# Moving the down-projection weight preparation one pipeline step later in the first FFN's prologue

A Trainium2 kernel in raw Bass, reviewed for correctness before it was run.

## The reference

~~~python
import numpy as np
import jax
import jax.numpy as jnp
def _softmax(x, axis=-1):
    return jax.nn.softmax(x, axis=axis)
def _gelu(x):
    return jax.nn.gelu(x, approximate=True)
def _silu(x):
    return jax.nn.silu(x)
def _sigmoid(x):
    return jax.nn.sigmoid(x)
def _layernorm(x, axis=-1, eps=1e-05):
    m = jnp.mean(x, axis=axis, keepdims=True)
    v = jnp.var(x, axis=axis, keepdims=True)
    return (x - m) / jnp.sqrt(v + eps)
def _scatter_add(tgt, idx, src, axis=0):
    return tgt.at[idx].add(src)
def _segment_sum(src, seg, n):
    return jax.ops.segment_sum(src, seg, n)
kernel_name = 'mk_macaron_d1_jaxref_r4_7bb860'
def setup_inputs(seed: int=0):
    np.random.seed(seed)
    _w = jnp.asarray
    def _L0_attn_setup():
        import jax, jax.numpy as jnp
        import numpy as np
        D_MODEL = 256
        N_HEAD = 16
        SEQ = 512
        BATCH = 2
        key = jax.random.key(seed)
        x = jax.random.normal(key, (BATCH, SEQ, D_MODEL), dtype=jnp.float32)
        return {'x': x}
    _L0_attn_in = _L0_attn_setup()
    def _L0_ffn_setup():
        import jax, jax.numpy as jnp
        import numpy as np
        BLOCK = 16
        _GRID = jnp.array([0.0, 0.5, 1.0, 1.5, 2.0, 3.0, 4.0, 6.0], dtype=jnp.float32)
        _MID = jnp.array([0.25, 0.75, 1.25, 1.75, 2.5, 3.5, 5.0], dtype=jnp.float32)
        def fp4_quant_dequant(x):
            shape = x.shape
            xb = x.reshape(shape[:-1] + (shape[-1] // BLOCK, BLOCK))
            scale = jnp.max(jnp.abs(xb), axis=-1, keepdims=True) / 6.0
            scale = jnp.maximum(scale, jnp.float32(1e-12))
            xn = xb / scale
            idx = jnp.searchsorted(_MID, jnp.abs(xn))
            q = _GRID[idx] * jnp.sign(xn) * scale
            return q.reshape(shape)
        def fp4_linear(x, w):
            xq = fp4_quant_dequant(x)
            wq = fp4_quant_dequant(w)
            return jnp.einsum('bsk,nk->bsn', xq, wq)
        key = jax.random.key(seed)
        k1, k2, k3, k4 = jax.random.split(key, 4)
        H, I = (256, 704)
        x = jax.random.normal(k1, (4, 1024, H), dtype=jnp.float32)
        w_gate = jax.random.normal(k2, (I, H), dtype=jnp.float32) * 0.02
        w_up = jax.random.normal(k3, (I, H), dtype=jnp.float32) * 0.02
        w_down = jax.random.normal(k4, (H, I), dtype=jnp.float32) * 0.02
        return {'x': x, 'w_gate': w_gate, 'w_up': w_up, 'w_down': w_down}
    _L0_ffn_in = _L0_ffn_setup()
    _d = {'L0_attn_x': _L0_attn_in['x'], 'L0_ffn_w_gate': _L0_ffn_in['w_gate'], 'L0_ffn_w_up': _L0_ffn_in['w_up'], 'L0_ffn_w_down': _L0_ffn_in['w_down']}
    _x0 = _d['L0_attn_x']
    _d['L0_attn_x'] = jax.random.normal(jax.random.fold_in(jax.random.key(seed), 1), (16, 512, 256), dtype=_x0.dtype)
    del _x0
    return _d
def reference(L0_attn_x, L0_ffn_w_gate, L0_ffn_w_up, L0_ffn_w_down):
    def _L0_attn_ref(x):
        import jax, jax.numpy as jnp
        import numpy as np
        D_MODEL = 256
        N_HEAD = 16
        SEQ = 512
        BATCH = 2
        B, S, D = x.shape
        H = N_HEAD
        hd = D // H
        qkv = x.reshape(B, S, H, hd).transpose(0, 2, 1, 3)
        q = k = v = qkv
        w = jnp.einsum('bhqd,bhkd->bhqk', q, k) / jnp.sqrt(jnp.asarray(hd, x.dtype))
        causal = jnp.tril(jnp.ones((S, S), dtype=bool))
        mask_value = jnp.finfo(w.dtype).min
        w = jnp.where(causal[None, None, :, :], w, mask_value)
        w = jax.nn.softmax(w, axis=-1)
        out = jnp.einsum('bhqk,bhkd->bhqd', w, v)
        return out.transpose(0, 2, 1, 3).reshape(B, S, D)
    def _L0_ffn_ref(x, w_gate, w_up, w_down):
        import jax, jax.numpy as jnp
        import numpy as np
        BLOCK = 16
        _GRID = jnp.array([0.0, 0.5, 1.0, 1.5, 2.0, 3.0, 4.0, 6.0], dtype=jnp.float32)
        _MID = jnp.array([0.25, 0.75, 1.25, 1.75, 2.5, 3.5, 5.0], dtype=jnp.float32)
        def fp4_quant_dequant(x):
            shape = x.shape
            xb = x.reshape(shape[:-1] + (shape[-1] // BLOCK, BLOCK))
            scale = jnp.max(jnp.abs(xb), axis=-1, keepdims=True) / 6.0
            scale = jnp.maximum(scale, jnp.float32(1e-12))
            xn = xb / scale
            idx = jnp.searchsorted(_MID, jnp.abs(xn))
            q = _GRID[idx] * jnp.sign(xn) * scale
            return q.reshape(shape)
        def fp4_linear(x, w):
            xq = fp4_quant_dequant(x)
            wq = fp4_quant_dequant(w)
            return jnp.einsum('bsk,nk->bsn', xq, wq)
        gate = fp4_linear(x, w_gate)
        y = fp4_linear(x, w_up)
        h = jax.nn.silu(gate) * y
        return fp4_linear(h, w_down)
    x = L0_attn_x
    x = x + 0.5 * _L0_ffn_ref(_layernorm(x, axis=-1), L0_ffn_w_gate, L0_ffn_w_up, L0_ffn_w_down)
    x = x + _L0_attn_ref(_layernorm(x, axis=-1))
    x = x + 0.5 * _L0_ffn_ref(_layernorm(x, axis=-1), L0_ffn_w_gate, L0_ffn_w_up, L0_ffn_w_down)
    return x
_drawn_inputs = setup_inputs
def setup_inputs(seed=0):
    import zlib
    import numpy as np
    out = dict(_drawn_inputs(seed))
    spreads = {}
    factors = {}
    for name, (base, spread) in spreads.items():
        noise = np.random.default_rng([zlib.crc32(name.encode()), seed]).standard_normal(out[name].shape)
        drawn = base * np.exp(spread * noise) if base else spread * noise
        out[name] = jnp.asarray(drawn.astype(out[name].dtype))
    for name, factor in factors.items():
        out[name] = (out[name] * factor).astype(out[name].dtype)
    return out
~~~

## The kernel before

This version passed the check below.

Parts that the change does not touch are left out, as marked.

~~~python
from contextlib import ExitStack
import numpy as np
import concourse.bass as bass
from concourse import mybir
F32 = mybir.dt.float32
F32R = mybir.dt.float32r
BF16 = mybir.dt.bfloat16
ALU = mybir.AluOpType
ACT = mybir.ActivationFunctionType
AX_X = mybir.AxisListType.X
ds = bass.ds
P = 128
BLK = 16
MAGIC = float(2.0 ** 22)
NUDGE = 1.0 + 2.0 ** -21
TINY = 1e-12
EPS = 1e-5
def macaron_kernel(nc, x_dram, wg_dram, wu_dram, wd_dram, out_dram):
    B, S, D = x_dram.shape
    I = wg_dram.shape[0]
    NT = B * S // P
    NPAIR = NT // 2
    KD = D // P
    NI = -(-I // P)
    IR = I - (NI - 1) * P
    HALF = I // 2
    XB, HB = D // BLK, I // BLK
    assert KD == 2 and NI == 6 and IR == 64 and HALF <= 512
    HD = 16
    H = D // HD
    TPS = S // P
    GH = 4
    NG = H // GH
    NGRP = B * NG
    assert TPS == 4 and NG == 4
    A_AT, B_AT, C_AT = (0, 1, 6), (2, 3, 5), (4, 7)
    ctx = ExitStack()
    with ctx:
        def sb(name, shape, dt=F32):
            return ctx.enter_context(nc.sbuf_tensor(name, shape, dt))
        def sem(name):
            return ctx.enter_context(nc.semaphore(name))
        duo = [ctx.enter_context(nc.psum_tensor(f"duo{i}", [P, 2, 512], F32)) for i in range(3)]
        bank = [duo[2][:, 0, :], duo[2][:, 1, :]]
        bank += [ctx.enter_context(nc.psum_tensor(f"bank{i}", [P, 512], F32))[:, :] for i in (6, 7)]
# ... lines 46 to 62 left out
        ARENA = 21504
# ... lines 64 to 86 left out
        silu = cv([2, HALF])
        y_sb = cv([2 * D])
        h_at = cv.at
        h = cv([2, 2, I])
        h_max, h_den, h_rs, h_ns = (cv([2, HB]) for _ in range(4))
        hn_at = cv.at
        h_n, h_y = cv([2, I]), cv([2, I])
        hq_at = cv.at
        h_q = cv([2, 2, I])
        h_mag, h_code = cv([2, I], BF16), cv([2, I], BF16)
        GUW = NI * D
        DW = KD * I
        WCOLS = [GUW, GUW, DW]
        WOFF = [0, GUW, 2 * GUW]
        w_src = cv([2 * GUW + DW])
        w_max, w_den, w_rs, w_ns = (cv([3, GUW // BLK]) for _ in range(4))
        gd_mag, gd_code = cv([GUW], BF16), cv([GUW], BF16)
        gd_n, u_n = Carve(hq_at)([GUW]), Carve(h_at)([GUW])
        cv = Carve(hn_at)
        u_mag, u_code = cv([GUW], BF16), cv([GUW], BF16)
        cv = Carve()
        vext = cv([2, TPS, H, 32])
        ltok = cv([2, TPS, GH, P], BF16)
        a_res = cv([TPS, GH, HD])
        LT = cv([NG, GH, S], BF16)
        RT = cv([NG, GH, S], BF16)
        prob = [cv([GH, S - kt * P]) for kt in range(TPS)]
        oT = cv([S])
        rsum = cv([TPS, GH])
        ctxo = cv([2, TPS, GH, HD])
        const_ready = sem("const_ready")
        passed = sem("passed")
        w_loaded = [sem(f"w_loaded_{k}") for k in ("gate", "up", "down")]
        wsem = {k: sem("w_" + k) for k in ("cleared", "max", "den", "rs", "ns", "n", "mag", "y", "code",
                                            "quant", "turned", "hi", "lo")}
        x_loaded = [sem("x_loaded0"), sem("x_loaded1")]
        stored = [sem("stored0"), sem("stored1")]
        NAMES = ("ln_bn", "ln_stats", "ln_var", "ln_pow", "ln_nt", "ln_rstd", "ln_centred", "ln_done",
                 "x_max", "x_den", "x_rs", "x_ns", "x_norm", "x_mag", "x_y", "x_code", "x_quant",
                 "x_turned", "xT_hi", "xT_lo", "gu", "silu", "h_mul",
                 "h_max", "h_den", "h_rs", "h_ns", "h_norm", "h_mag", "h_y", "h_code", "h_quant",
                 "h_turned", "hT_hi", "hT_lo", "y", "y_read", "x_added")
        ffn_sem = [{k: sem(f"f{f}_{k}") for k in NAMES} for f in range(2)]
        ANAMES = ("ln_bn", "ln_stats", "ln_var", "ln_pow", "ln_nt", "ln_rstd", "ln_done",
                  "ones", "part_a", "res_a", "part_b", "part_c", "copies", "l_turned", "l_copied",
                  "scores", "probs", "mask", "pv", "o_copied", "o_turned", "rsum", "ctx", "x_added")
        at = {k: sem("a_" + k) for k in ANAMES}
        r_loaded = [sem("r_loaded0"), sem("r_loaded1")]
        self_p = sem("self_p")
        def at_least(eng, s, v):
            if not (isinstance(v, int) and v <= 0):
                eng.wait_ge(s, v)
        def apart(eng):
            eng.sem_inc(passed, 1)
        def blocks(v):
            return v.rearrange("p (n b) -> p n b", b=BLK)
        def per_block(v, n):
            return v.rearrange("p (n b) -> p n b", b=1).broadcast_to([P, n, BLK])
        class Step:
            def __init__(self, j, u, first=None):
                self.j, self.u, self.s = j, u, 2 * j + u
                self.least = self.s if first is None else first
            def has(self, lag, n):
                return not isinstance(self.s, int) or 0 <= self.s - lag < n
            def half(self, k):
                return self.j + (self.u + k) // 2
        LAG = 3
        def run_steps(eng, step):
            for s in range(2, 4):
                step(Step(s // 2, s % 2))
            with eng.Fori(2, NPAIR // 2 - 1) as j:
                for u in range(2):
                    step(Step(j, u))
            for s in range(NPAIR - 2, NPAIR + LAG):
                step(Step(s // 2, s % 2))
        def wrows(v, n):
            return v.rearrange("p (t k) -> p t k", t=n)
        w_gu = [wrows(w_src[:, WOFF[i]:WOFF[i] + GUW], NI) for i in range(2)]
        w_dn = wrows(w_src[:, WOFF[2]:WOFF[2] + DW], KD)
        TURNS = []
        for i in range(2):
            for k in range(KD):
                TURNS.append((i, k, 0, 4))
                TURNS.append((i, k, 4, NI))
        for k in range(NI):
            TURNS.append((2, k, 0, KD))
        GATE, UP, DOWN = ([m for m, turn in enumerate(TURNS) if turn[0] == i] for i in range(3))
        DOWN_BANKS = 3
        def w_bank(m):
            if m < DOWN[0]:
                return duo[m // 2 % 2][:, m % 2, :]
            return bank[1 + (m - DOWN[0]) % DOWN_BANKS]
        def w_parts(i):
            n = WCOLS[i]
            xn, mag, code = ((gd_n, gd_mag, gd_code), (u_n, u_mag, u_code))[i % 2]
            return w_src[:, WOFF[i]:WOFF[i] + n], xn[:, 0:n], mag[:, 0:n], code[:, 0:n]
        def w_blocks(v, i):
            return v[:, i, 0:WCOLS[i] // BLK]
        def w_sync(sp, i):
            if i < 2:
                w = (wg_dram, wu_dram)[i]
                sp.dma_start(w_gu[i][:, 0:NI - 1, :],
                             w[0:(NI - 1) * P, :].rearrange("(t p) k -> p t k", p=P)).then_inc(w_loaded[i], 16)
                sp.dma_start(w_gu[i][0:IR, NI - 1, :], w[(NI - 1) * P:I, :]).then_inc(w_loaded[i], 16)
            else:
                sp.dma_start(w_dn, wd_dram.rearrange("(t p) k -> p t k", p=P)).then_inc(w_loaded[i], 16)
        def w_clear(dve):
            for i in range(2):
                dve.memset(w_gu[i][IR:P, NI - 1, :], 0.0).then_inc(wsem["cleared"], 1)
            dve.memset(dn_lo[IR:P, NI - 1, :].bitcast(F32), 0.0).then_inc(wsem["cleared"], 1)
        def w_top(dve, i):
            if i == 0:
                dve.wait_ge(wsem["cleared"], 3)
            dve.wait_ge(w_loaded[i], 32 if i < 2 else 16)
            dve.tensor_reduce(w_blocks(w_max, i), blocks(w_parts(i)[0]), AX_X, ALU.max,
                              apply_absolute_value=True).then_inc(wsem["max"], 1)
        def w_den_(dve, i):
            dve.wait_ge(wsem["max"], i + 1)
            dve.tensor_scalar(w_blocks(w_den, i), w_blocks(w_max, i), NUDGE / 6.0, NUDGE * TINY, ALU.mult,
                              ALU.max).then_inc(wsem["den"], 1)
        def w_rs_(dve, i):
            dve.wait_ge(wsem["den"], i + 1)
            dve.reciprocal(w_blocks(w_rs, i), w_blocks(w_den, i)).then_inc(wsem["rs"], 1)
        def w_norm(eng, i):
            src, xn, _, _ = w_parts(i)
            eng.wait_ge(wsem["rs"], i + 1)
            if i == 2:
                eng.wait_ge(wsem["y"], 1)
            eng.tensor_tensor(blocks(xn), blocks(src), per_block(w_blocks(w_rs, i), WCOLS[i] // BLK),
                              ALU.mult).then_inc(wsem["n"], 1)
        def w_mag(act, i):
            _, xn, mag, _ = w_parts(i)
            act.wait_ge(wsem["n"], i + 1)
            if i == 2:
                act.wait_ge(wsem["code"], 1)
            act.activation(mag, xn, ACT.Abs, scale=MAGIC).then_inc(wsem["mag"], 1)
        def w_grid_y(dve, i):
            src, xn, mag, _ = w_parts(i)
# ... lines 225 to 323 left out
        def ffn_tensor(pe, f):
            q = ffn_sem[f]
            pT, h4, h2, pY = bank[0], bank[1], bank[2], bank[3]
            def turn_h(g, t, par):
                T = 2 * g + t
                pe.wait_ge(q["h_quant"], T + 1)
                at_least(pe, q["hT_lo"], 2 * T - 1)
                for k in range(4):
                    mm = pe.transpose(h4[:, k * P:(k + 1) * P], h_q[:, par, t, k * P:(k + 1) * P], ident[:, :])
                mm.then_inc(q["h_turned"], 1)
                at_least(pe, q["hT_lo"], 2 * T)
                pe.transpose(h2[:, 0:P], h_q[:, par, t, 4 * P:5 * P], ident[:, :])
                pe.transpose(h2[0:IR, P:2 * P], h_q[:, par, t, 5 * P:I], ident[:, :]).then_inc(q["h_turned"], 1)
            def gate_up(d, u):
                t, c = divmod(u, 2)
                if u == 0:
                    pe.wait_ge(q["xT_lo"], d + 1)
                at_least(pe, q["h_mul"], 4 * d + u - 1)
                gate, up = duo[u % 2][:, 0, 0:HALF], duo[u % 2][:, 1, 0:HALF]
                gc, uc = c * HALF, I + c * HALF
                for k in range(KD):
                    for o, col in ((gate, gc), (up, uc)):
                        pe.matmul(o, xT_hi[:, t, k, :], gu_hi[:, k, col:col + HALF], start=(k == 0), stop=False)
                        pe.matmul(o, xT_hi[:, t, k, :], gu_lo[:, k, col:col + HALF], start=False, stop=False)
                    for o, col in ((gate, gc), (up, uc)):
                        mm = pe.matmul(o, xT_lo[:, t, k, :], gu_hi[:, k, col:col + HALF], start=False,
                                       stop=(k == KD - 1))
                mm.then_inc(q["gu"], 1)
            def turn_x(a):
                pe.wait_ge(q["x_quant"], a + 1)
                at_least(pe, q["xT_lo"], a)
                for i in range(4):
                    mm = pe.transpose(pT[:, i * P:(i + 1) * P], x_q[:, i * P:(i + 1) * P], ident[:, :])
                mm.then_inc(q["x_turned"], 1)
            def down(g):
                at_least(pe, q["y_read"], g)
                for t in range(2):
                    pe.wait_ge(q["hT_lo"], 4 * g + 2 * t + 2)
                    o = pY[:, t * D:(t + 1) * D]
                    for k in range(NI):
                        pe.matmul(o, hT_hi[:, t, k, :], dn_hi[:, k, :], start=(k == 0), stop=False)
                        mm = pe.matmul(o, hT_hi[:, t, k, :], dn_lo[:, k, :], start=False, stop=(k == NI - 1))
                        if k < NI - 1:
                            pe.matmul(o, hT_lo[:, t, k, :], dn_hi[:, k, :], start=False, stop=False)
                mm.then_inc(q["y"], 1)
            def step(st):
                s, par = st.s, (st.u + 1) % 2
                g = st.has(3, NPAIR)
                d = st.has(1, NPAIR)
                if g:
                    turn_h(s - 3, 0, par)
                if d:
                    gate_up(s - 1, 0)
                    gate_up(s - 1, 1)
                if g:
                    turn_h(s - 3, 1, par)
                if d:
                    gate_up(s - 1, 2)
                    gate_up(s - 1, 3)
                if st.has(0, NPAIR):
                    turn_x(s)
                if g:
                    down(s - 3)
            if f == 0:
                w_turn(pe, GATE)
                w_turn(pe, UP)
            turn_x(0)
            if f == 0:
                pe.wait_ge(wsem["lo"], DOWN[0])
            step(Step(0, 1))
            if f == 0:
                w_turn(pe, DOWN)
            run_steps(pe, step)
        def ffn_scalar(act, f):
            q = ffn_sem[f]
            pT, h4, h2, pY = bank[0], bank[1], bank[2], bank[3]
            def h_mag_(e, t):
                act.wait_ge(q["h_norm"], 2 * e + t + 1)
                at_least(act, q["h_code"], 2 * e + t - 1)
                act.activation(h_mag[:, t, :], h_n[:, t, :], ACT.Abs, scale=MAGIC).then_inc(q["h_mag"], 1)
            def h_hi(g, t):
                T = 2 * g + t
                act.wait_ge(q["h_turned"], 2 * T + 1)
                act.activation(hT_hi[:, t, 0:4, :], h4[:, :].rearrange("p (k n) -> p k n", k=4),
                               ACT.Copy).then_inc(q["hT_hi"], 1)
                act.wait_ge(q["h_turned"], 2 * T + 2)
                act.activation(hT_hi[:, t, 4, :], h2[:, 0:P], ACT.Copy)
                act.activation(hT_hi[0:IR, t, 5, :], h2[0:IR, P:2 * P], ACT.Copy).then_inc(q["hT_hi"], 1)
            def gate(d, u):
                act.wait_ge(q["gu"], 4 * d + u + 1)
                act.activation(silu[:, u % 2, :], duo[u % 2][:, 0, 0:HALF], ACT.Silu).then_inc(q["silu"], 1)
            def x_hi(a):
                act.wait_ge(q["x_turned"], a + 1)
                act.activation(xT_hi[:, :, :, :], pT[:, :].rearrange("p (t k n) -> p t k n", t=2, k=KD),
                               ACT.Copy).then_inc(q["xT_hi"], 1)
            def x_mag_(n):
                act.wait_ge(q["x_norm"], n + 1)
                at_least(act, q["x_code"], n)
                act.activation(x_mag, x_n, ACT.Abs, scale=MAGIC).then_inc(q["x_mag"], 1)
            def ln_apply(n):
                at_least(act, q["x_norm"], n)
                act.wait_ge(q["ln_stats"], n + 1)
                for t in range(2):
                    op = act.activation(xh[:, t, :], x[:, ds(2 * n + t, 1), :].rearrange("p t d -> p (t d)"),
                                        ACT.Identity, bias=mv[:, t, 0:1], scale=-1.0)
                op.then_inc(q["ln_centred"], 1)
                act.wait_ge(q["ln_rstd"], n + 1)
                act.wait_ge(q["ln_centred"], n + 1)
                for t in range(2):
                    op = act.activation(xh[:, t, :], xh[:, t, :], ACT.Copy, scale=rstd[:, t:t + 1])
                op.then_inc(q["ln_done"], 1)
            def y_half(g):
                act.wait_ge(q["y"], g + 1)
                at_least(act, q["x_added"], g)
                act.activation(y_sb, pY[:, :], ACT.Copy, scale=0.5).then_inc(q["y_read"], 1)
            def step(st):
                s = st.s
                e, g, d = st.has(2, NPAIR), st.has(3, NPAIR), st.has(1, NPAIR)
                if st.has(4, NPAIR):
                    y_half(s - 4)
                if e:
                    h_mag_(s - 2, 0)
                if g:
                    h_hi(s - 3, 0)
                if e:
                    h_mag_(s - 2, 1)
                if d:
                    gate(s - 1, 0)
                    gate(s - 1, 1)
                if g:
                    h_hi(s - 3, 1)
                if st.has(-1, NPAIR):
                    ln_apply(s + 1)
                if d:
                    gate(s - 1, 2)
                    gate(s - 1, 3)
                if st.has(0, NPAIR):
                    x_hi(s)
                if st.has(-1, NPAIR):
                    x_mag_(s + 1)
            ln_apply(0)
            if f == 0:
                w_mag(act, 0)
                w_mag(act, 1)
            x_mag_(0)
            if f == 0:
                w_hi(act, GATE)
                w_hi(act, UP)
            x_hi(0)
            ln_apply(1)
            if f == 0:
                w_mag(act, 2)
            x_mag_(1)
            step(Step(0, 1))
            if f == 0:
                w_hi(act, DOWN)
            run_steps(act, step)
            y_half(NPAIR - 1)
        def rstd_steps(pool, q, n, base, sign=1.0):
            pool.wait_ge(q["ln_stats"], base + 1)
            apart(pool)
            v, r, t = veps[:, 0:n], rstd[:, 0:n], newton[:, 0:n]
            pool.tensor_scalar(v, mv[:, 0:n, 1], EPS, None, ALU.add).then_inc(q["ln_var"], 1)
            pool.wait_ge(q["ln_var"], base + 1)
            pool.tensor_tensor(r, v, neg_half[:, 0:n], ALU.pow).then_inc(q["ln_pow"], 1)
            pool.wait_ge(q["ln_pow"], base + 1)
            pool.tensor_tensor(t, r, r, ALU.mult).then_inc(q["ln_nt"], 1)
            pool.wait_ge(q["ln_nt"], 3 * base + 1)
            pool.tensor_tensor(t, t, v, ALU.mult).then_inc(q["ln_nt"], 1)
            pool.wait_ge(q["ln_nt"], 3 * base + 2)
            apart(pool)
            pool.tensor_scalar(t, t, -0.5 * sign, 1.5 * sign, ALU.mult, ALU.add).then_inc(q["ln_nt"], 1)
            pool.wait_ge(q["ln_nt"], 3 * base + 3)
            pool.tensor_tensor(r, r, t, ALU.mult).then_inc(q["ln_rstd"], 1)
        def ffn_pool(pool, f):
            q = ffn_sem[f]
            def x_quant(a):
                pool.wait_ge(q["x_code"], a + 1)
                at_least(pool, q["x_turned"], a)
                pool.tensor_tensor(blocks(x_q), blocks(x_code), per_block(x_ns, 2 * XB),
                                   ALU.mult).then_inc(q["x_quant"], 1)
            def h_quant(e, t, par):
                pool.wait_ge(q["h_code"], 2 * e + t + 1)
                at_least(pool, q["h_turned"], 4 * (e - 2) + 2 * t + 2)
                pool.tensor_tensor(blocks(h_q[:, par, t, :]), blocks(h_code[:, t, :]),
                                   per_block(h_ns[:, t, :], HB), ALU.mult).then_inc(q["h_quant"], 1)
            def x_norm(n):
                pool.wait_ge(q["x_rs"], n + 1)
                at_least(pool, q["x_quant"], n)
                apart(pool)
                pool.tensor_scalar(x_ns, x_max, -1.0 / 6.0, -TINY, ALU.mult, ALU.min).then_inc(q["x_ns"], 1)
                pool.tensor_tensor(blocks(x_n), xh.rearrange("p t (n b) -> p (t n) b", b=BLK),
                                   per_block(x_rs, 2 * XB), ALU.mult).then_inc(q["x_norm"], 1)
            def h_norm(d, t, par):
                pool.wait_ge(q["h_rs"], 2 * d + t + 1)
                at_least(pool, q["h_quant"], 2 * d + t - 1)
                apart(pool)
                pool.tensor_scalar(h_ns[:, t, :], h_max[:, t, :], -1.0 / 6.0, -TINY, ALU.mult,
                                   ALU.min).then_inc(q["h_ns"], 1)
                pool.tensor_tensor(blocks(h_n[:, t, :]), blocks(h[:, par, t, :]),
                                   per_block(h_rs[:, t, :], HB), ALU.mult).then_inc(q["h_norm"], 1)
            def add_y(g):
                pool.wait_ge(q["y_read"], g + 1)
                xp = x[:, ds(2 * g, 2), :]
                pool.tensor_tensor(xp, xp, y_sb.rearrange("p (t d) -> p t d", t=2),
                                   ALU.add).then_inc(q["x_added"], 1)
            def step(st):
                s = st.s
                e, d, n = st.has(2, NPAIR), st.has(1, NPAIR), st.has(-1, NPAIR)
                if st.has(0, NPAIR):
                    pool.wait_ge(q["x_ns"], s + 1)
                    x_quant(s)
                if n:
                    rstd_steps(pool, q, 2, s + 1, sign=-1.0)
                if st.has(4, NPAIR):
                    add_y(s - 4)
                if e:
                    pool.wait_ge(q["h_ns"], 2 * (s - 2) + 2)
                    h_quant(s - 2, 0, st.u)
                    h_quant(s - 2, 1, st.u)
                if d:
                    h_norm(s - 1, 0, (st.u + 1) % 2)
                if n:
                    x_norm(s + 1)
                if d:
                    h_norm(s - 1, 1, (st.u + 1) % 2)
            rstd_steps(pool, q, 2, 0, sign=-1.0)
            if f == 0:
                w_norm(pool, 1)
                w_scale(pool, 0)
                w_scale(pool, 1)
                w_quant(pool, 0)
            x_norm(0)
            if f == 0:
                w_quant(pool, 1)
            pool.wait_ge(q["x_ns"], 1)
            x_quant(0)
            rstd_steps(pool, q, 2, 1, sign=-1.0)
            if f == 0:
                w_norm(pool, 2)
                w_scale(pool, 2)
            x_norm(1)
            if f == 0:
                w_quant(pool, 2)
            step(Step(0, 1))
            run_steps(pool, step)
            add_y(NPAIR - 1)
        def ffn_vector(dve, f):
            q = ffn_sem[f]
            pT, h4, h2, pY = bank[0], bank[1], bank[2], bank[3]
            def ln_stats(n, st):
                if f == 0:
                    dve.wait_ge(x_loaded[(st.u + 1) % 2], 16 * (st.half(1) + 1))
                for t in range(2):
                    bn = dve.bn_stats(stats[:, t, :], x[:, ds(2 * n + t, 1), :].rearrange("p t d -> p (t d)"))
                bn.then_inc(q["ln_bn"], 1)
            def ln_aggr(n):
                dve.wait_ge(q["ln_bn"], n + 1)
                at_least(dve, q["ln_done"], n)
                apart(dve)
                dve.bn_aggr(mv[:, 0, :], stats[:, 0, :])
                dve.bn_aggr(mv[:, 1, :], stats[:, 1, :]).then_inc(q["ln_stats"], 1)
            def x_top(n):
                dve.wait_ge(q["ln_done"], n + 1)
                dve.tensor_reduce(x_max, xh.rearrange("p t (n b) -> p (t n) b", b=BLK), AX_X, ALU.max,
                                  apply_absolute_value=True).then_inc(q["x_max"], 1)
            def h_top(d, t, par):
                dve.wait_ge(q["h_mul"], 4 * d + 2 * t + 2)
                at_least(dve, q["h_norm"], 2 * d + t - 1)
                dve.tensor_reduce(h_max[:, t, :], blocks(h[:, par, t, :]), AX_X, ALU.max,
                                  apply_absolute_value=True).then_inc(q["h_max"], 1)
            def den(mx, to, key, i):
                dve.wait_ge(q[key + "_max"], i + 1)
                dve.tensor_scalar(to, mx, NUDGE / 6.0, NUDGE * TINY, ALU.mult, ALU.max).then_inc(q[key + "_den"], 1)
            def rs(frm, to, key, i):
                dve.wait_ge(q[key + "_den"], i + 1)
                dve.reciprocal(to, frm).then_inc(q[key + "_rs"], 1)
            def grid_y(mag, xn, y, key, i):
                dve.wait_ge(q[key + "_mag"], i + 1)
                dve.scalar_tensor_tensor(out=y, in0=mag, scalar=1.5 * MAGIC, in1=xn, op0=ALU.max,
                                         op1=ALU.add).then_inc(q[key + "_y"], 1)
            def grid_code(mag, y, code, key, i, done):
                dve.wait_ge(q[key + "_y"], i + 1)
                at_least(dve, q[key + "_quant"], done)
                dve.scalar_tensor_tensor(out=code, in0=mag, scalar=1.5 * MAGIC, in1=y, op0=ALU.max,
                                         op1=ALU.subtract).then_inc(q[key + "_code"], 1)
            def h_lo(g, t, part):
                T = 2 * g + t
                if part == 0:
                    dve.wait_ge(q["hT_hi"], 2 * T + 1)
                    dve.tensor_tensor(hT_lo[:, t, 0:4, :], h4[:, :].rearrange("p (k n) -> p k n", k=4),
                                      hT_hi[:, t, 0:4, :].bitcast(F32), ALU.subtract).then_inc(q["hT_lo"], 1)
                else:
                    dve.wait_ge(q["hT_hi"], 2 * T + 2)
                    dve.tensor_tensor(hT_lo[:, t, 4, :], h2[:, 0:P], hT_hi[:, t, 4, :].bitcast(F32), ALU.subtract)
                    dve.tensor_tensor(hT_hi[IR:P, t, 5, :], h2[0:IR, P:2 * P], hT_hi[0:IR, t, 5, :].bitcast(F32),
                                      ALU.subtract).then_inc(q["hT_lo"], 1)
            def h_mul(d, u, par):
                t, c = divmod(u, 2)
                at_least(dve, q["h_norm"], 2 * (d - 2) + t + 1)
                dve.wait_ge(q["silu"], 4 * d + u + 1)
                dve.tensor_tensor(h[:, par, t, c * HALF:(c + 1) * HALF], silu[:, u % 2, :],
                                  duo[u % 2][:, 1, 0:HALF], ALU.mult).then_inc(q["h_mul"], 1)
            def x_lo(a):
                dve.wait_ge(q["xT_hi"], a + 1)
                dve.tensor_tensor(xT_lo[:, :, :, :], pT[:, :].rearrange("p (t k n) -> p t k n", t=2, k=KD),
                                  xT_hi[:, :, :, :].bitcast(F32), ALU.subtract).then_inc(q["xT_lo"], 1)
            def step(st):
                s = st.s
                par = (st.u + 1) % 2
                n, a, d, e, g = (st.has(k, NPAIR) for k in (-1, 0, 1, 2, 3))
                if n:
                    ln_stats(s + 1, st)
# ... lines 637 to 652 left out
                if e:
                    grid_y(h_mag[:, 1, :], h_n[:, 1, :], h_y[:, 1, :], "h", 2 * s - 3)
                if d:
                    h_mul(s - 1, 1, par)
                if e:
                    grid_code(h_mag[:, 1, :], h_y[:, 1, :], h_code[:, 1, :], "h", 2 * s - 3, 2 * s - 4)
                if d:
                    h_top(s - 1, 0, par)
                if g:
                    h_lo(s - 3, 1, 0)
                if d:
                    den(h_max[:, 0, :], h_den[:, 0, :], "h", 2 * s - 2)
                if g:
                    h_lo(s - 3, 1, 1)
                if d:
                    rs(h_den[:, 0, :], h_rs[:, 0, :], "h", 2 * s - 2)
                if n:
                    x_top(s + 1)
                if d:
                    h_mul(s - 1, 2, par)
                if n:
                    den(x_max, x_den, "x", s + 1)
                if d:
                    h_mul(s - 1, 3, par)
                if n:
                    rs(x_den, x_rs, "x", s + 1)
                if d:
                    h_top(s - 1, 1, par)
                if a:
                    x_lo(s)
                if d:
                    den(h_max[:, 1, :], h_den[:, 1, :], "h", 2 * s - 1)
                    rs(h_den[:, 1, :], h_rs[:, 1, :], "h", 2 * s - 1)
            if f == 0:
                w_clear(dve)
                w_top(dve, 0)
            ln_stats(0, Step(-1, 1))
            if f == 0:
                w_den_(dve, 0)
            ln_aggr(0)
            if f == 0:
                w_rs_(dve, 0)
                w_norm(dve, 0)
                w_top(dve, 1)
                w_den_(dve, 1)
                w_rs_(dve, 1)
                w_grid_y(dve, 0)
                w_grid_code(dve, 0)
            x_top(0)
            den(x_max, x_den, "x", 0)
            rs(x_den, x_rs, "x", 0)
            if f == 0:
                w_grid_y(dve, 1)
                w_grid_code(dve, 1)
            ln_stats(1, Step(0, 0))
            grid_y(x_mag, x_n, x_y, "x", 0)
            ln_aggr(1)
            grid_code(x_mag, x_y, x_code, "x", 0, 0)
            if f == 0:
                w_top(dve, 2)
                w_den_(dve, 2)
                w_lo(dve, GATE)
                w_rs_(dve, 2)
                w_lo(dve, UP)
            x_lo(0)
            x_top(1)
            den(x_max, x_den, "x", 1)
            rs(x_den, x_rs, "x", 1)
            if f == 0:
                w_grid_y(dve, 2)
                w_grid_code(dve, 2)
            step(Step(0, 1))
            if f == 0:
                w_lo(dve, DOWN)
            run_steps(dve, step)
        class Grp:
            def __init__(self, j, c):
                self.j, self.c, self.G = j, c, 8 * j + c
            def has(self, k):
                return not isinstance(self.G, int) or 0 <= self.G + k < NGRP
            def seq(self, k):
                m = (self.c + k) // 4
                return 2 * self.j + m, m % 2
        def run_groups(eng, step):
            for c in (-3, -2, -1):
                step(Grp(0, c))
            for c in range(8):
                step(Grp(0, c))
            with eng.Fori(1, NGRP // 8 - 1) as j:
                for c in range(8):
                    step(Grp(j, c))
            for c in range(8):
                step(Grp(NGRP // 8 - 1, c))
            step(Grp(NGRP // 8, 0))
        def attn_sync(sp):
            def step(st):
                k = st.G + 2
                if st.has(2):
                    g, slot = (st.c + 2) % 4, (st.c + 2) % 2
                    sp.wait_ge(at["l_copied"], 2 * k + 2)
                    apart(sp)
                    at_least(sp, at["scores"], 8 * (k - 3))
                    apart(sp)
                    at_least(sp, r_loaded[slot], 32 * st_half(st))
                    apart(sp)
                    sp.dma_start(RT[0:P - HD, g, :, :], LT[HD:P, g, :, :]).then_inc(r_loaded[slot], 16)
                    sp.dma_start(RT[P - HD:P, g, :, :], LT[0:HD, g, :, :]).then_inc(r_loaded[slot], 16)
            def st_half(st):
                return 4 * st.j + (st.c + 2) // 2
            run_groups(sp, step)
        def attn_tensor(pe):
            pO, pT = bank[2], bank[3]
            def turn_l(st, v):
                k = st.G + 2
                g, slot = (st.c + 2) % 4, (st.c + 2) % 2
                if v == 0:
                    pe.wait_ge(at["part_c"], k + 1)
                at_least(pe, at["l_copied"], 2 * k + v)
                at_least(pe, at["ctx"], st.G - 1)
                o = pT[:, :].bitcast(BF16).rearrange("p (h n) -> p h n", h=2)
                for hh in range(2):
                    for t in range(TPS):
                        mm = pe.transpose(o[:, hh, t * P:(t + 1) * P], ltok[:, slot, t, 2 * v + hh, :], ident_bf[:, :])
                mm.then_inc(at["l_turned"], 1)
            def score(st, kt, hp):
                n = 8 * st.G + 2 * kt + hp
                g = st.c % 4
                if kt == 0 and hp == 0:
                    pe.wait_ge(r_loaded[st.c % 2], 32 * (4 * st.j + st.c // 2 + 1))
                pos = 2 * kt + hp
                at_least(pe, at["probs"], n - {0: 1, 1: 1, 2: 4}.get(pos, 2))
                w = S - kt * P
                for hh in range(2):
                    hd = 2 * hp + hh
                    mm = pe.matmul(duo[pos % 3][:, hh, 0:w], LT[:, g, hd, kt * P:(kt + 1) * P],
                                   RT[:, g, hd, kt * P:S], start=True, stop=True)
                mm.then_inc(at["scores"], 1)
            def pv(st, kt, k):
                G = st.G + k
                _, par = st.seq(k)
# ... lines 793 to 1030 left out
_INS = ["L0_attn_x", "L0_ffn_w_gate", "L0_ffn_w_up", "L0_ffn_w_down"]
def kernel(**inputs):
# ... lines 1033 to 1038 left out
    for name in _INS:
        a = _np.ascontiguousarray(inputs[name])
        arrays[f"in_{name}"] = a
        args.append(nc.dram_tensor(f"in_{name}", a.shape, _mybir.dt.from_np(a.dtype), kind="ExternalInput").ap())
    out = nc.dram_tensor("out", arrays["in_L0_attn_x"].shape, _mybir.dt.float32, kind="ExternalOutput").ap()
# ... lines 1044 to 1047 left out
~~~

## The change

The first FFN must quantise, transpose and split its three weight matrices before its pipeline can run at full rate, but the down projection is first needed only in step 3. The change lets the engines run `Step(0, 1)` and `Step(1, 0)` around the down-weight work. The quantising (`w_grid_y`, `w_grid_code`, `w_quant`) falls between the two steps, and the transposes and hi/lo split fall after the second. `run_steps` now opens with `Step(1, 1)`, so every step still runs exactly once, and token work starts earlier while the down weights are prepared behind it.

~~~diff
--- before.py
+++ after.py
@@ -151,10 +151,9 @@
             def half(self, k):
                 return self.j + (self.u + k) // 2
         LAG = 3
         def run_steps(eng, step):
-            for s in range(2, 4):
-                step(Step(s // 2, s % 2))
+            step(Step(1, 1))
             with eng.Fori(2, NPAIR // 2 - 1) as j:
                 for u in range(2):
                     step(Step(j, u))
             for s in range(NPAIR - 2, NPAIR + LAG):
@@ -390,8 +389,9 @@
             turn_x(0)
             if f == 0:
                 pe.wait_ge(wsem["lo"], DOWN[0])
             step(Step(0, 1))
+            step(Step(1, 0))
             if f == 0:
                 w_turn(pe, DOWN)
             run_steps(pe, step)
         def ffn_scalar(act, f):
@@ -474,8 +474,9 @@
             if f == 0:
                 w_mag(act, 2)
             x_mag_(1)
             step(Step(0, 1))
+            step(Step(1, 0))
             if f == 0:
                 w_hi(act, DOWN)
             run_steps(act, step)
             y_half(NPAIR - 1)
@@ -562,11 +563,12 @@
             if f == 0:
                 w_norm(pool, 2)
                 w_scale(pool, 2)
             x_norm(1)
+            step(Step(0, 1))
             if f == 0:
                 w_quant(pool, 2)
-            step(Step(0, 1))
+            step(Step(1, 0))
             run_steps(pool, step)
             add_y(NPAIR - 1)
         def ffn_vector(dve, f):
             q = ffn_sem[f]
@@ -717,12 +719,13 @@
             x_lo(0)
             x_top(1)
             den(x_max, x_den, "x", 1)
             rs(x_den, x_rs, "x", 1)
+            step(Step(0, 1))
             if f == 0:
                 w_grid_y(dve, 2)
                 w_grid_code(dve, 2)
-            step(Step(0, 1))
+            step(Step(1, 0))
             if f == 0:
                 w_lo(dve, DOWN)
             run_steps(dve, step)
         class Grp:
~~~

## The check

The check is the build for the chip, then a run in the instruction-level simulator with its race detector on. The run must end, and the outputs must be finite and agree with the reference within bounds. The ways it can end:

A. it passes
B. a data race: two accesses to the same memory (SBUF, PSUM or DRAM) that nothing orders, a PSUM bank conflict among them
C. a semaphore race: a wait that different increments can meet, or an increment or clear that is not ordered with a wait and can change what the wait sees
D. deadlock or hang: instructions wait on each other for ever, whether the build finds the cycle, the simulator stops, or the run times out
E. NaN or inf turns up in an output or on the way
F. wrong values: finite, but they differ from the reference by more than the check allows
G. a read of memory that was never written or still holds another tile's data, or an access out of bounds
H. the build refuses the kernel: no space, an operand or instruction that the hardware rules do not allow, or a check of the builder such as low-precision accumulation
I. the chip stops the program with an error

## The review, before the run

**Step coverage.** TensorE, ScalarE, GpSimd and VectorE each gain an explicit `step(Step(1, 0))`, and `run_steps` drops it. The order is therefore still s = 1, 2, 3, loop, tail for both `f`. A user of `run_steps` in the omitted lines would lose a step, but none is visible.

**Deadlock.** VectorE now runs `Step(0, 1)`, grid 2, `Step(1, 0)`, `w_lo(DOWN)`. GpSimd runs `Step(0, 1)`, `w_quant(2)`, `Step(1, 0)`. ScalarE and TensorE run both steps, then `w_hi` and `w_turn`. `w_mag(act, 2)` waits for `w_norm(pool, 2)` and `w_grid_code(dve, 0)`, which both still precede the steps. Nothing in steps 1 or 2 waits on the down weights. No cycle found.

**`gd_n` against `h_q`.** `gd_n` is carved at `hq_at`. For i = 2 it spans 1408 floats, exactly `h_q` parity 0. The first overwrite is `h_quant(0, 0, 0)` in GpSimd's `Step(1, 0)`, which waits for `h_code` >= 1. VectorE produces that in its `Step(1, 0)`, after `w_grid_y(dve, 2)`. GpSimd's `w_quant(2)` also precedes it. Safe.

**Other overlays.** `u_n` over `h`, and `u_mag`/`u_code` over `h_n`/`h_y`, belong to the up matrix, finished before `Step(0, 1)`. `w_src` has its own range, so its later read by `w_turn` is safe.

**PSUM in steps 1 and 2.** TensorE runs `gate_up` (`duo[0]`, `duo[1]`) and `turn_x` (`bank[0]`). With g negative there is no `turn_h` or `down`, so banks 1 to 3 are free when `w_turn(DOWN)` begins.

**PSUM after `w_turn(DOWN)`: least trust.** `GATE` and `UP` are turns 0–7 and `DOWN` is 8–13. `w_bank` returns `bank[1 + (m - DOWN[0]) % DOWN_BANKS]`:
- bank 1: m = 8, 11
- bank 2: m = 9, 12
- bank 3: m = 10, 13

Rotation over three banks needs turn 13 to wait only until turn 10 is drained, that is `lo` >= 11. Turns 11, 12 and 13 may then still be waiting for ScalarE's `w_hi` and VectorE's `w_lo`. The body of `w_turn` is omitted, so this distance is inferred from the bank count.

TensorE's next instructions are `turn_h(0, 0, 0)` in `Step(1, 1)`, which write `h4 = bank[1]` and then `h2 = bank[2]`. Their guards are:
- `pe.wait_ge(q["h_quant"], T + 1)`, which is `h_quant` >= 1.
- `at_least(pe, q["hT_lo"], 2 * T - 1)`, which is -1 and emits nothing.
- `at_least(pe, q["hT_lo"], 2 * T)`, which is 0 and emits nothing.

Before the change, `h_quant` >= 1 carried the missing order. It follows `h_code` >= 1 from VectorE's `Step(1, 0)`, which stood after `w_lo(dve, DOWN)` in VectorE's program. Now `Step(1, 0)` precedes `w_lo(dve, DOWN)`, and on ScalarE it precedes `w_hi(act, DOWN)`. `h_quant` >= 1 can be met before any down turn is drained.

So nothing orders TensorE's write of `bank[1]` after the `w_hi`/`w_lo` reads of turn 11, or its write of `bank[2]` after the reads of turn 12. The overlap is likely in time too, because `turn_h` follows turn 13 at once. The Trainium skill's PSUM page adds that TensorE writing a bank and quadrant while VectorE or ScalarE reads it is a collision, not a stall. Damaged values would land in `dn_hi`/`dn_lo`, but the race detector should report first.

**Bank 3 and the weight reads.** `down(0)` waits for `hT_lo` >= 2, which VectorE raises after `w_lo(DOWN)`. So `pY` and the reads of `dn_hi`/`dn_lo` remain ordered.

**Numerics, shapes, build.** The arithmetic, operands and allocations are unchanged. The second FFN sees the same sequence as before.

Chances: A 6%, B 83%, C 2%, D 4%, E 1%, F 2%, G 1%, H 1%, I 0%.

Forecast: B

## The result

The version failed with a data race.

~~~text
PsumBankConflict: PSUM bank conflict (core 0): PE WRITE(duo2) and the earlier Activation READ(duo2) both use PSUM bank 5, partitions 0-31, and nothing orders them: the earlier instruction is Activation instruction #48 and engine PE is only synchronized with Activation instructions through #47. Two engines may not access one 2048-byte PSUM bank within the same 32-partition quadrant at the same time, reads included and whether or not their bytes overlap (here partitions 0-127 on Activation and 0-127 on PE): the bank is one single-ported RAM per partition and the hardware does not arbitrate. On trn2 the NEFF runs to completion and NRT reports TRAINIUM_NC_ERROR_TYPE_PSUM_COLLISION (NRT_EXEC_COMPLETED_WITH_ERR, code 1004), a colliding read can return corrupted data and a colliding Activation or DVE write is mostly dropped; measured for every pairing of a PE write, an Activation read or write and a DVE read or write in one block, clean across quadrants and across banks. Order the two with a semaphore wait, or put them on different banks. (neuron-cc's scheduler fences such pairs, in a pass concourse does not run; Tile serializes the accesses to each PSUM bank.)
Prior Instruction I-2472 : ACT Activation wait:S[w_turned]>=12 out=[dt.float32r@dn_hi_set+768:[[1536, 128], [1, 256]]] in=[dt.float32@duo2_set+512:[[1024, 128], [1, 256]], 0, 1, 0] func=ActivationFunctionType.Copy  update:S[w_hi]++1
Current Instruction I-4271 :  PE Matmult wait:S[f0_h_quant]>=1 out=[dt.float32@duo2_set+512:[[1024, 128], [1, 128]]] in=[dt.float32@ident_set:[[128, 128], [1, 128]], dt.float32@arena_set+9888:[[21504, 128], [1, 128]]] start_tensor_calc=True stop_tensor_calc=True is_transpose=True tile_size=(128, 128) tile_position=(0, 0) 
~~~

## The repair

A later version passed the same check. Against the failing version:

~~~diff
--- before.py
+++ after.py
@@ -142,18 +142,20 @@
             return v.rearrange("p (n b) -> p n b", b=BLK)
         def per_block(v, n):
             return v.rearrange("p (n b) -> p n b", b=1).broadcast_to([P, n, BLK])
         class Step:
             def __init__(self, j, u, first=None):
                 self.j, self.u, self.s = j, u, 2 * j + u
                 self.least = self.s if first is None else first
             def has(self, lag, n):
                 return not isinstance(self.s, int) or 0 <= self.s - lag < n
+            def is_step(self, s):
+                return isinstance(self.s, int) and self.s == s
             def half(self, k):
                 return self.j + (self.u + k) // 2
         LAG = 3
         def run_steps(eng, step):
             step(Step(1, 1))
             with eng.Fori(2, NPAIR // 2 - 1) as j:
                 for u in range(2):
                     step(Step(j, u))
             for s in range(NPAIR - 2, NPAIR + LAG):
@@ -387,18 +389,19 @@
                 w_turn(pe, GATE)
                 w_turn(pe, UP)
             turn_x(0)
             if f == 0:
                 pe.wait_ge(wsem["lo"], DOWN[0])
             step(Step(0, 1))
             step(Step(1, 0))
             if f == 0:
                 w_turn(pe, DOWN)
+                pe.wait_ge(wsem["lo"], len(TURNS))
             run_steps(pe, step)
         def ffn_scalar(act, f):
             q = ffn_sem[f]
             pT, h4, h2, pY = bank[0], bank[1], bank[2], bank[3]
             def h_mag_(e, t):
                 act.wait_ge(q["h_norm"], 2 * e + t + 1)
                 at_least(act, q["h_code"], 2 * e + t - 1)
                 act.activation(h_mag[:, t, :], h_n[:, t, :], ACT.Abs, scale=MAGIC).then_inc(q["h_mag"], 1)
             def h_hi(g, t):
@@ -453,37 +456,37 @@
                 if g:
                     h_hi(s - 3, 1)
                 if st.has(-1, NPAIR):
                     ln_apply(s + 1)
                 if d:
                     gate(s - 1, 2)
                     gate(s - 1, 3)
                 if st.has(0, NPAIR):
                     x_hi(s)
+                if f == 0 and st.is_step(2):
+                    w_hi(act, DOWN)
                 if st.has(-1, NPAIR):
                     x_mag_(s + 1)
             ln_apply(0)
             if f == 0:
                 w_mag(act, 0)
                 w_mag(act, 1)
             x_mag_(0)
             if f == 0:
                 w_hi(act, GATE)
                 w_hi(act, UP)
             x_hi(0)
             ln_apply(1)
             if f == 0:
                 w_mag(act, 2)
             x_mag_(1)
             step(Step(0, 1))
             step(Step(1, 0))
-            if f == 0:
-                w_hi(act, DOWN)
             run_steps(act, step)
             y_half(NPAIR - 1)
         def rstd_steps(pool, q, n, base, sign=1.0):
             pool.wait_ge(q["ln_stats"], base + 1)
             apart(pool)
             v, r, t = veps[:, 0:n], rstd[:, 0:n], newton[:, 0:n]
             pool.tensor_scalar(v, mv[:, 0:n, 1], EPS, None, ALU.add).then_inc(q["ln_var"], 1)
             pool.wait_ge(q["ln_var"], base + 1)
             pool.tensor_tensor(r, v, neg_half[:, 0:n], ALU.pow).then_inc(q["ln_pow"], 1)
@@ -676,18 +679,20 @@
                     den(x_max, x_den, "x", s + 1)
                 if d:
                     h_mul(s - 1, 3, par)
                 if n:
                     rs(x_den, x_rs, "x", s + 1)
                 if d:
                     h_top(s - 1, 1, par)
                 if a:
                     x_lo(s)
+                if f == 0 and st.is_step(2):
+                    w_lo(dve, DOWN)
                 if d:
                     den(h_max[:, 1, :], h_den[:, 1, :], "h", 2 * s - 1)
                     rs(h_den[:, 1, :], h_rs[:, 1, :], "h", 2 * s - 1)
             if f == 0:
                 w_clear(dve)
                 w_top(dve, 0)
             ln_stats(0, Step(-1, 1))
             if f == 0:
                 w_den_(dve, 0)
@@ -719,20 +724,18 @@
             x_lo(0)
             x_top(1)
             den(x_max, x_den, "x", 1)
             rs(x_den, x_rs, "x", 1)
             step(Step(0, 1))
             if f == 0:
                 w_grid_y(dve, 2)
                 w_grid_code(dve, 2)
             step(Step(1, 0))
-            if f == 0:
-                w_lo(dve, DOWN)
             run_steps(dve, step)
         class Grp:
             def __init__(self, j, c):
                 self.j, self.c, self.G = j, c, 8 * j + c
             def has(self, k):
                 return not isinstance(self.G, int) or 0 <= self.G + k < NGRP
             def seq(self, k):
                 m = (self.c + k) // 4
                 return 2 * self.j + m, m % 2
~~~

## Which parts matter

Each of these was run through the same check:

- only the part of the repair at lines 151 to 151 (from `def half(self, k):`) of the failing version: failed with a data race, as before
- only the part of the repair at lines 396 to 396 (from `run_steps(pe, step)`) of the failing version: passed the check
- only the part of the repair at lines 479 to 480 (from `if f == 0:`) of the failing version: deadlocked ("DeadlockException: Deadlock detected! / simulate(): machine quiescent with 21 timeline(s) still parked — deadlock: /   core 0 I-2469: parked on SemWait { wait: SyncWait { sync_type: semaphore, id: 154, ant_name: Some("f0_h_turned"), wait_mode: sem_ge_imm, wait_value: Some(1), wait_reg: None }, receive_overhead_ns: 8 }")
- only the part of the repair at lines 728 to 729 (from `if f == 0:`) of the failing version: deadlocked ("DeadlockException: Deadlock detected! / simulate(): machine quiescent with 14 timeline(s) still parked — deadlock: /   core 0 I-2472: parked on SemWait { wait: SyncWait { sync_type: semaphore, id: 115, ant_name: Some("w_turned"), wait_mode: sem_ge_imm, wait_value: Some(12), wait_reg: None }, receive_overhead_ns: 8 }")

## Why

**The fault.** PSUM banks are handed from the down-weight turns to the FFN's transposes, and after the change no wait covers that hand-over. `bank[1]` is `duo[2][:, 1, :]`, the second half of `duo2`, which the tool calls PSUM bank 5. Two of its users meet here in the first FFN:

- The down turns use `bank[1 + (m - DOWN[0]) % DOWN_BANKS]`. `TURNS` has 8 entries for gate and up and 6 for down, so m = 8 and m = 11 land in `bank[1]`.
- `turn_h` uses it as `h4`.

**The two instructions.** The Activation waits for `w_turned` >= 12 and writes `dn_hi_set+768`. Since 768 = 3 * 256, this is the hi copy of k = 3, turn 11. The PE instruction waits for `f0_h_quant` >= 1 and transposes into `duo2_set+512`. That is the first transpose of `turn_h(0, 0, 0)` in `Step(1, 1)`, directly after `w_turn(pe, DOWN)`. Its other guard, `at_least(pe, q["hT_lo"], 2 * T - 1)`, has the value -1 and emits nothing.

**How the order was lost.** `h_quant` >= 1 follows `h_code`, which follows `h_mag`. Before the change, ScalarE made the first `h_mag` in step 2, after `w_hi(act, DOWN)`. VectorE made the first `h_code` in step 2, after `w_lo(dve, DOWN)`. Program order on those engines therefore made `h_quant` >= 1 imply that the down banks were drained. The change put `step(Step(1, 0))` ahead of both calls, so the same count no longer says anything about turns 11 to 13.

What remains is the rotation wait inside `w_turn`, whose body is left out. A distance of three would drain turn 10 before turn 13 and leave turn 11 open. The message fits this: PE is synchronised through Activation #47, and #48 is turn 11's copy.

**The repair.** `pe.wait_ge(wsem["lo"], len(TURNS))` makes TensorE wait for all 14 lo steps before `run_steps`. Run alone, it passed. It cures the race, and VectorE's reads of the down banks are finished by then. The check's acceptance shows that the ScalarE reads are ordered as well. It covers banks 2 and 3 of the list too.

**The other parts.**

- `is_step` alone failed with a data race, as before. It only defines a method.
- Removing `w_hi(act, DOWN)` from its place, alone, deadlocked. ScalarE's `h_hi(0, 0)` in `Step(1, 1)` waits for `h_turned` >= 1. TensorE raises that in `turn_h`, which stands after `w_turn(pe, DOWN)`. TensorE is presumably stuck there, since the drains of the down banks no longer happen.
- Removing `w_lo(dve, DOWN)` alone deadlocked on `w_turned` >= 12. ScalarE waits for turn 11, and TensorE must be held before completing it for want of a down drain. This supports the rotation distance of three.

The two deadlocks come from a removal without the matching insertion. In the repair, both calls reappear inside step 2, after `x_hi(s)` and `x_lo(s)`. That move is not needed for correctness. The move without the TensorE wait was not run; by the code it would still race, because `h_mag_(0, t)` and the visible `grid_code` still precede the moved calls.

**Not settled.** The message reports a missing order. It does not show that the accesses overlapped in time, or whether any value was damaged. With a rotation distance of three, the conflict on `bank[2]` between turn 12 and `h2` follows from the code, but the tool stopped before it.

## On a chip

Yes, whenever the two accesses coincide: the Trainium skill's page "PSUM — Partial Sum Buffer" says a TensorE write and a ScalarE or VectorE read in one bank and quadrant are not arbitrated, raise `PSUM_COLLISION` (status 1004) and can return wrong data, here into `dn_hi` and `dn_lo`. Even without coincidence, a late read of turn 11 would find `turn_h` data in the bank. How often the timing would meet on a chip was not run.

## The review in hindsight

The forecast and the cause were right. The deciding step was to write out the first-trip guards of `turn_h(0, 0, 0)`, see that both `hT_lo` waits are zero or less, and ask what `h_quant` >= 1 still implied once "`Step(1, 0)` precedes `w_lo(dve, DOWN)`". It named the bank and turn 11, exactly the pair in the message. The three-bank wait distance was rightly marked as inferred.

One flaw is real but small. "The overlap is likely in time too, because `turn_h` follows turn 13 at once" is not supported. `turn_h` also waits for `h_quant` >= 1, and the message calls the Activation read the earlier instruction without showing an overlap. The race stands on the missing order alone.

## What to carry to other kernels

When a block of work moves past a pipeline step, list the orderings that held only because the block came before that step on some engine, and re-derive each one from the waits that remain. Work out the guards of the first trips with numbers, since a helper such as `at_least` emits nothing for zero or less and can leave a shared PSUM bank protected by indirect chains alone. Where a prologue hands banks to the main pipeline, check that the engine that writes next has a wait that covers the last read of each bank by every engine that drains it; here adding one such wait, alone, passed the check.
